# A change to a kernel

A Trainium2 kernel in raw Bass. Each change is traced through the code before it is run; then its result is given, and at the end why.

## The inputs

From the reference program:

~~~python
kernel_name = 'mk_recurrent_d1_jaxref_r2_1e5ea2'
~~~

The reference program's inputs, by name, type and shape:

~~~text
L0_attn_x: float32 [16, 1024, 512]
L0_attn_W_el: float32 [512, 24]
L0_attn_b_el: float32 [24]
L0_attn_W_le: float32 [24, 512]
L0_attn_b_le: float32 [512]
L0_ffn_router_w: float32 [8, 512]
L0_ffn_expert_weights: float32 [8, 512, 512]
~~~

## The kernel

This version passes the check below. Parts that the changes do not touch are left out, as marked.

~~~python
import math
from contextlib import ExitStack
import numpy as np
import concourse.bass as bass
from concourse import mybir
F32 = mybir.dt.float32
F16 = mybir.dt.float16
I32 = mybir.dt.int32
BF16 = mybir.dt.bfloat16
ALU = mybir.AluOpType
ACT = mybir.ActivationFunctionType
AXX = mybir.AxisListType.X
RMAX = bass.bass_isa.ReduceOp.max
P = 128
HALVES = 2
GOLAY_N, GOLAY_R = 24, 12
XS = 1024.0
CS = 16384.0
WS = 16384.0
EPS = 1e-5
INFO_W = 64
GT = 4
U = 4
BLOCKS = (2, 4, 8, 16, 32)
def fourier_constants(E):
    H = E // 2
# ... lines 27 to 37 left out
    C = E // P
# ... lines 39 to 47 left out
    for head in (0, *range(NE - 1, 1, -1)):
        path += [(head, b) for b in range(1, NE if head == 0 else head)]
    return path
def routing_constants(NE, cap, TB):
    path = pair_path(NE)
    head, partner = np.asarray(path).T
    low, high = np.minimum(head, partner), np.maximum(head, partner)
# ... lines 55 to 64 left out
def build(nc, x_in, W_el, b_el, W_le, b_le, router_w, experts, consts, out):
    B, S, E = x_in.shape
    NE = experts.shape[0]
    N = B * S
    T = N // P
    C = E // P
    H = E // 2
    CH = H // P
    Q = H // 2
    TB = U * GT
    R = T // TB
    assert R == NE and Q == P
    NL = NE + GOLAY_N
# ... lines 78 to 83 stand in the diff
    XR = NX // U
# ... lines 85 to 92 stand in the diff
    info_dram = nc.dram_tensor("token_info", (N, INFO_W), F32, kind="Internal").ap()
    info_tiles = info_dram.rearrange("(t p) w -> p t w", p=P)
# ... lines 95 to 98 left out
    with ctx:
        def sb(name, shape, dt=F32):
            return ctx.enter_context(nc.sbuf_tensor(name, shape, dt))
        def sem(name):
            return ctx.enter_context(nc.semaphore(name))
        w_hi = sb("w_hi", [P, NE, C, E], F16)
        w_lo = sb("w_lo", [P, NE, C, E], F16)
        arena = sb("arena", [P, 12288])
# ... lines 107 to 119 left out
        avg = sb("avg", [P, P])
# ... lines 121 to 134 stand in the diff
        rsc = sb("rsc", [P, 8, NE, TB])
# ... lines 136 to 165 left out
        psum = ctx.enter_context(nc.psum_tensor("banks", [P, 8, 512], F32))
# ... lines 167 to 183 left out
        diff = arena[:, 0:NE * CH * E].rearrange("p (s c e) -> p s c e", s=NE, c=CH)
        raw = arena[:, NE * CH * E:NE * CH * E + LH * C * E].rearrange("p (s c e) -> p s c e", s=LH, c=C)
        quart = w_lo[:, :, :, :].rearrange("p s c e -> p (s c e)").bitcast(F32).rearrange("p (s c e) -> p s c e", s=NE, c=CH)
        scr = w_hi[:, :, :, :].rearrange("p s c e -> p (s c e)").bitcast(F32)
# ... lines 188 to 195 left out
        wle = scr[0:96, 5120:5120 + E]
        wlpm = scr[0:96, 5632:5632 + E]
        wlh = scr[0:96, 6144:6144 + E // 2].bitcast(BF16)
# ... lines 199 to 205 stand in the diff
        (m1, m2, mx1, mx2, zs, d2, e2, p1, p2, den, w1, w2, nlow, nhigh, fix, kmax, kmin,
         slotf) = (rsm[:, i] for i in range(18))
        oh12, ux12 = rsc[:, 2:4], rsc[:, 6:8]
        p12, w12 = (rsm[:, i:i + 2] for i in (7, 10))
        tokTf = latT[:, 0, 0:2 * P].rearrange("p (h t) -> p h t", h=2)
        to_tile = latT[:, 1, 0:2 * NT].rearrange("p (h t) -> p h t", h=2)
        onehot = xT4[:, :, :, :].rearrange("p b c n -> p (b c n)")[:, 0:T * 2 * NE].rearrange(
            "p (t s e) -> p t s e", s=2, e=NE)
        info_bits = info[:, :, 16:64].bitcast(BF16).rearrange("p t (g c) -> p t g c", g=3)
        def two(t, i):
            return t[:, i:i + 2 * E].rearrange("p (s e) -> p s e", s=2)
        def two16(t, i):
            return t[:, i:i + E].bitcast(F16).rearrange("p (s e) -> p s e", s=2)
        x2 = xb[:, 0:U * E].rearrange("p (s e) -> p s e", s=U)
        raw2, uv2, o2, ysb2, s2, sg2 = (two(xb, U * E + 2 * E * i) for i in range(6))
        yp2 = raw2[:, :, H:E]
        t2, z2, g2 = (two(arena, 2 * E * i) for i in range(3))
        NB = 2 * C + 1
        HB = NB * P // 2
        part_at = (6 * E, 6 * E + HB, 17 * E, 18 * E)
        turn_at = (6 * E + 2 * HB, 6 * E + 3 * HB, 19 * E, 20 * E)
        parts = [arena[:, a:a + (HB if r < 2 else E)].bitcast(F16) for r, a in enumerate(part_at)]
        facing = [arena[:, a:a + (HB if r < 2 else E)].bitcast(F16).rearrange("p (m n) -> p m n", n=P) for r, a in enumerate(turn_at)]
        hi4, lo4 = [t[:, 0:E] for t in parts], [t[:, E:2 * E] for t in parts]
        bits2 = [t[:, 2 * E:2 * E + 96].bitcast(BF16) for t in parts[0:2]]
        hl4 = [t[:, 0:2 * C].rearrange("p (v c) n -> p v c n", v=2) for t in facing]
        bT2 = [t[0:96, 2 * C].bitcast(BF16) for t in facing[0:2]]
        acc2 = two(arena, 11 * E)
        ebuf = arena[:, 13 * E:(13 + U) * E].rearrange("p (s e) -> p s e", s=U)
        v, at = {}, 0
        for name, m in (("st", 12), ("mv", 4), ("ve", 2), ("sd", 2), ("r0", 2), ("rt", 2), ("mu", 5), ("cnt", 5), ("ly", 5),
                        ("D", 1), ("wD", 1), ("a", 1), ("b", 1), ("arg", C), ("ph", C), ("s1", C), ("q1", C), ("q2", C)):
# ... lines 238 to 241 left out
        def sems(names):
# ... lines 243 to 250 stand in the diff
        far_stored = sem("far_stored")
        c_mm, c_copied, c_lo_ready, m_mm, wel_ready, m_copied, rt_mm, wcat_raw, wmean_mm, wcat_ready, wle_ready = sems(
            "c_mm c_copied c_lo_ready m_mm wel_ready m_copied rt_mm wcat_raw wmean_mm wcat_ready wle_ready")
        norm_ready, norm_red, norm_root, wsc_ready, wpm_ready, whi_ready, wsum_ready, wlo_ready = sems(
            "norm_ready norm_red norm_root wsc_ready wpm_ready whi_ready wsum_ready wlo_ready")
        sort_init, iota_ready = sems("sort_init iota_ready")
        t1_done, t1_copied, mm1_done, latT_copied, back_done, lat_copied = sems(
            "t1_done t1_copied mm1_done latT_copied back_done lat_copied")
        stats_ready, aggr_ready, var_ready, sd_ready, newton, rstd_ready = sems(
            "stats_ready aggr_ready var_ready sd_ready newton rstd_ready")
        route_a, route_c, route_d, dx_ready, exp_ready, corr_ready, bits_copied = sems(
            "route_a route_c route_d dx_ready exp_ready corr_ready bits_copied")
# ... lines 263 to 269 stand in the diff
        ld_x2 = [sem(f"ld_x2_{i}") for i in range(U)]
        ld_e = [sem(f"ld_e{i}") for i in range(U)]
        stored = [sem(f"stored{i}") for i in range(2)]
        extra_stored = [sem(f"extra_stored{i}") for i in range(2)]
        inf_init, gidx_ready, sidx_ready, raw_ready, uv_ready, hi_ready, split_ready = sems(
            "inf_init gidx_ready sidx_ready raw_ready uv_ready hi_ready split_ready")
        coef_mul, coef_sum, coef_ready, x_done, x_scaled, acc_init, acc_ready = sems("coef_mul coef_sum coef_ready x_done x_scaled acc_init acc_ready")
        turned = [sem(f"turned{i}") for i in range(2)]
        uvT_done, hl_ready = sems("uvT_done hl_ready")
        split_seen, bits_seen, y_seen, sum_seen = sems("split_seen bits_seen y_seen sum_seen")
        bits_in, pad_ready, e_done, t_ready, z_ready, g_ready, y_done, y_copied, s_ready, sg_ready, o_ready = sems(
            "bits_in pad_ready e_done t_ready z_ready g_ready y_done y_copied s_ready sg_ready o_ready")
        yp_ready = sem("yp_ready")
        TURN = (0, 1, 3, 5)
        block = ctx.enter_context(nc.Block())
        def after(eng, s, v):
# ... lines 286 to 302 stand in the diff
            with eng.Fori(XR + 1, MR - 1) as i:
                for k in range(U):
                    step(i, k)
# ... lines 306 to 315 left out
        def parts_free(eng, i, k):
            if extra(i) or (first_main(i) and k < 2):
                after(eng, uvT_done, i * U + k - 3)
            else:
# ... lines 320 to 327 stand in the diff
                after(sp, t1_done, GT * ((i - 1) * U + k + 1))
# ... lines 329 to 335 stand in the diff
            sp.dma_start(rtr, router_w).then_inc(ld_router, 16)
            load(0, 0)
            sp.dma_start(cst[:, :], consts).then_inc(ld_cst, 16)
            sp.dma_start(welraw, W_el.rearrange("(c p) n -> p c n", p=P)).then_inc(ld_small, 16)
            sp.dma_start(bel[:, :], b_el.partition_broadcast(P)).then_inc(ld_small, 16)
            load(0, 1)
            sp.wait_ge(zeroed, 1)
            for g in range(3):
                sp.dma_start(wle[32 * g:32 * g + GOLAY_N, :], W_le).then_inc(ld_small, 16)
                sp.dma_start(wle[32 * g + GOLAY_N:32 * g + GOLAY_N + 1, :], b_le.rearrange("(a e) -> a e", a=1)).then_inc(ld_small, 16)
            load_expert(0)
            load_expert(1)
            load(0, 2)
            load(0, 3)
            sp.wait_ge(ld_cst, 16)
# ... lines 351 to 375 stand in the diff
                sp.sem_inc(split_seen, 1)
                sp.wait_ge(bits_in, m + 1)
                sp.sem_inc(bits_seen, 1)
                if first_main(i) and k < 2:
                    sp.wait_ge(x_done, NX - 4 + k + 1)
                else:
                    sp.wait_ge(y_done, m - 1)
                sp.sem_inc(y_seen, 1)
                sp.dma_start_transpose(facing[b], parts[b]).then_inc(turned[b], 16)
            def extra_sum(i, k):
                m = (i - XR) * U + k
                if not first_main(i):
                    sp.wait_ge(t_ready, m - U + 1)
                    sp.sem_inc(sum_seen, 1)
                which = sp.value_load(tile_exp[0:1, 2, bass.ds(m, 1)], min_val=0, max_val=NX - 1)
                sp.dma_start(ebuf[:, k], extra_dram[bass.ds(which, 1)].rearrange("o p e -> p (o e)")).then_inc(ld_e[k], 16)
            def step(i, k, last=False):
                if not (last and k + 2 >= U):
                    turn_main(*at(i, k, 2))
                    extra_sum(*at(i, k, 2))
# ... lines 396 to 407 left out
        def _(pool):
            G = nc.gpsimd
# ... lines 410 to 414 left out
            G.memset(wle, 0.0).then_inc(zeroed, 1)
            G.memset(wcat[:, :, :], 0.0).then_inc(zeroed, 1)
            G.memset(avg[:, :], 1.0 / E)
            G.memset(ones[:, :], 1.0).then_inc(ones_ready, 1)
# ... lines 419 to 423 left out
            G.tensor_copy(ident_h[:, :], ident[:, :]).then_inc(ident_ready, 1)
            G.iota(tok[:, 1, :], pattern=[[P, TB]], base=-P * TB, channel_multiplier=1).then_inc(iota_ready, 1)
            link(G.memset(info[:, :, :], 0.0))
            G.memset(info_bits[:, :, :, GOLAY_N:GOLAY_N + 1], 1.0).then_inc(info_init, 1)
            def halves(e):
# ... lines 429 to 460 stand in the diff
            for h in range(2):
                pool.indirect_dma_start(out=tokT[:, h], out_offset=None, in_=pair_tokens,
                                        in_offset=bass.IndirectOffsetOnAxis(ap=trow[:, h:h + 1], axis=1)).then_inc(rows_loaded, 16)
            pool.wait_ge(info_stored, 16 * R)
# ... lines 465 to 494 left out
            def step(i, k, last=False):
                m, j, b = (i - XR) * U + k, i * U + k, k % 2
                pool.wait_ge(sg_ready, m + 1)
                if not (first_main(i) and k < 2):
                    pool.wait_ge(stored[b], 16 * ((i - XR) * (U // 2) + k // 2))
                G.tensor_tensor(o2[:, b], sg2[:, b], x2[:, k], ALU.add).then_inc(o_ready, 1)
                if not (last and k + 2 >= U):
                    main_coef(*at(i, k, 2))
                pool.wait_ge(sidx_ready, m + 1)
                if not last:
                    pool.wait_ge(gidx_ready, j + U + 1)
                pool.wait_ge(o_ready, m + 1)
                pool.sem_inc(o_seen, 1)
                if not last:
                    gather(k)
                scatter_out(k)
            for k in range(U):
# ... lines 512 to 517 stand in the diff
            main_coef(XR, 0)
            main_coef(XR, 1)
            main_rounds(pool, step)
            for b in range(2):
                pool.wait_ge(stored[b], 16 * (T // 2))
        @block.scalar
        def _(act):
            def turn_copy(i, k, q):
# ... lines 526 to 529 left out
                nc.scalar.activation(xT4[:, k % 2, :, q * P:(q + 1) * P], psum[:, TURN[q]].rearrange("p (c n) -> p c n", c=C),
                                     ACT.Copy).then_inc(t1_copied, 1)
            def norm(e):
# ... lines 533 to 542 stand in the diff
                turn_copy(0, 0, q)
# ... lines 544 to 548 left out
            nc.scalar.activation(v["q2"], v["ph"], ACT.Sin, scale=0.5).then_inc(act_setup, 1)
# ... lines 550 to 560 left out
            nc.scalar.activation(msb, psum[:, 2, 0:C * GOLAY_N].rearrange("p (c n) -> p c n", c=C), ACT.Copy,
                                 scale=1.0 / CS).then_inc(m_copied, 1)
            act.wait_ge(rt_mm, 1)
# ... lines 564 to 575 stand in the diff
                after(act, back_done, g - 1)
                nc.scalar.activation(latT[:, k % 2], psum[:, 2], ACT.Copy).then_inc(latT_copied, 1)
# ... lines 578 to 581 left out
            def bits_copy(n):
                act.wait_ge(corr_ready, n + 1)
                after(act, info_stored, 16 * n)
                for c in range(3):
                    last = nc.scalar.activation(info_bits[:, :, c, 0:GOLAY_N], bits.rearrange("p n t -> p t n"), ACT.Copy)
                last.then_inc(bits_copied, 1)
            def info_store(n):
# ... lines 589 to 600 stand in the diff
                latT_copy(i, k)
# ... lines 602 to 635 stand in the diff
                parts_free(act, i, k)
                nc.scalar.activation(bits2[b], inf2[:, k, 16:64].bitcast(BF16), ACT.Copy).then_inc(bits_in, 1)
            def gather_index(i, k):
                nc.scalar.activation(gidx[:, k:k + 1], tile_tok[:, bass.ds(i * U + k, 1)], ACT.Copy).then_inc(gidx_ready, 1)
            def high_part(i, k):
# ... lines 641 to 643 left out
                nc.scalar.activation(hi4[ring(i, k)], uv2[:, b], ACT.Copy, scale=inf2[:, k, 1:2]).then_inc(hi_ready, 1)
            def turned_copy(n):
                act.wait_ge(uvT_done, n + 1)
                after(act, x_done, n - 3)
                nc.scalar.activation(hl4[n % 4], psum[:, n % 2].bitcast(F16).rearrange("p (v c n) -> p v c n", v=2, c=C),
                                     ACT.Copy).then_inc(hl_ready, 1)
# ... lines 650 to 663 left out
            def step(i, k, last=False):
                m, b = (i - XR) * U + k, k % 2
                if not (last and k + 2 >= U):
                    high_part(*at(i, k, 2))
                act.wait_ge(y_done, m + 1)
                if not (first_main(i) and k < 2):
                    act.wait_ge(s_ready, m - 1)
                nc.scalar.activation(ysb2[:, b, Q:E], psum[:, 2 + b, Q:E], ACT.Copy, scale=1.0 / (XS * CS)).then_inc(y_copied, 1)
                act.wait_ge(z_ready, m + 1)
                if not (first_main(i) and k < 2):
                    act.wait_ge(sg_ready, m - 1)
                nc.scalar.activation(g2[:, b], z2[:, b], ACT.Silu, bias=inf2[:, k, 2:3]).then_inc(g_ready, 1)
                if not (last and k + 2 >= U):
                    bits_part(*at(i, k, 2))
                if not first_main(i):
                    act.wait_ge(stored[b], 16 * ((i - XR - 1) * (U // 2) + k // 2 + 1))
                nc.scalar.activation(sidx[:, k:k + 1], tile_tok[:, bass.ds(i * U + k, 1)], ACT.Copy).then_inc(sidx_ready, 1)
                if not last:
                    gather_index(i + 1, k)
# ... lines 683 to 694 left out
        def _(dve):
# ... lines 696 to 793 left out
            V.tensor_tensor(wcat[:, CH:C, NE:NL], msb[:, 0:CH], msb[:, CH:C], ALU.subtract).then_inc(wcat_raw, 1)
            dve.wait_ge(wmean_mm, 1)
            V.tensor_tensor(wcat[:, :, 0:NL], wcat[:, :, 0:NL], psum[:, 4, 0:NL].unsqueeze(1).broadcast_to([P, C, NL]),
                            ALU.subtract).then_inc(wcat_ready, 1)
            def scales():
                dve.wait_ge(norm_root, 1)
                link(V.tensor_scalar(norm_all[:, :], norm_all[:, :], 1e-18, None, ALU.max))
                link(V.reciprocal(wscale[:, :, 0], norm_all[:, :]))
                V.tensor_scalar(unscale[:, :], norm_all[:, :], 0.5 / (XS * WS), None, ALU.mult)
# ... lines 803 to 818 stand in the diff
                ins = V.bn_stats(st6[:, k * GT + q], xbuf[:, k, q])
                if q == GT - 1:
# ... lines 821 to 832 stand in the diff
                def first():
# ... lines 834 to 841 left out
                def factor():
                    dve.wait_ge(newton, 4 * i + 3)
# ... lines 844 to 850 stand in the diff
                return a.rearrange("p n t -> p t n")
# ... lines 852 to 855 left out
            def tiles_of(i, k):
                return [lambda q=q: stat(i, k, q) for q in range(GT)]
            def choose(n, beside=NONE):
                lk = chain(route_a, 12 * n)
# ... lines 860 to 880 left out
                V.tensor_tensor(d2, m2, m1, ALU.subtract).then_inc(dx_ready, 1)
# ... lines 882 to 888 left out
                V.tensor_tensor(pairs[:, :, :], each(kmax, NQ), along(key_c, NQ), ALU.is_equal).then_inc(pairs_ready, 1)
            def weigh(n, beside=NONE):
                lk = chain(route_c, 8 * n)
                dve.wait_ge(exp_ready, n + 1)
# ... lines 893 to 901 stand in the diff
                lk(V.tensor_scalar(den, den, 1e-6, None, ALU.add), beside[4])
# ... lines 903 to 909 stand in the diff
            def place(n, buf, earlier, beside=NONE):
                lk = chain(route_d, 5 * n)
                totals = psum[:, 7, 0:NQ * TB].rearrange("p (q t) -> p q t", q=NQ)
                within = psum[:, 6, 0:NQ * TB].rearrange("p (q t) -> p q t", q=NQ)
                dve.wait_ge(rank_mm, n + 1)
                V.tensor_scalar(tokf[:, :], tokf[:, :], float(P * TB), None, ALU.add)
                lk(V.tensor_tensor(totals[:, :, 0], totals[:, :, 0], used[:, :], ALU.add), beside[0])
                lk(V.tensor_tensor_scan(ranks.rearrange("p q t -> p (q t)"), carry_c, psum[:, 7, 0:NQ * TB], 0.0,
                                        ALU.mult, ALU.add), beside[1])
                V.tensor_copy(used[:, :], ranks[:, :, TB - 1])
                lk(V.tensor_tensor(slots[:, :, :], within, ranks[:, :, :], ALU.add), beside[2])
                lk(V.tensor_tensor(slots[:, :, :], slots[:, :, :], pairs[:, :, :], ALU.mult), beside[3])
                lk(V.tensor_reduce(slotf, over(slots), AXX, ALU.add))
# ... lines 923 to 980 stand in the diff
            V.memset(tcmp[:, NQ:NQ + 1], 0.0)
# ... lines 982 to 1007 left out
            low = 0
            high = NE - 1
            for head in range(NE - 1, 1, -1):
                V.tensor_copy(before[:, high:high + head - 1], end[:, low:low + head - 1])
                low, high = high, high + head - 1
# ... lines 1013 to 1020 left out
            V.tensor_tensor(live, before, base, ALU.is_le)
# ... lines 1022 to 1040 stand in the diff
            link(V.scalar_tensor_tensor(tokTf[:, 1], iota_c, tsel[:, 1, 2:3], tokTf[:, 1], ALU.is_lt, ALU.mult))
            V.scalar_tensor_tensor(tokTf[:, 1], iota_c, tsel[:, 1, 1:2], tokTf[:, 1], ALU.is_ge, ALU.mult).then_inc(rows_float, 1)
            dve.wait_ge(toks_mm, 1)
            V.tensor_copy(tile_tok[:, :], psum[:, 5, 0:NT]).then_inc(tiles_ready, 1)
            def halves_of(i, k):
                n, b = i * U + k, k % 2
                dve.wait_ge(ld_x2[k], 32 * (i + 1))
                after(dve, hi_ready, n - 1)
                if extra(i) or first_main(i):
                    after(dve, split_ready, n - 1)
                V.tensor_tensor(raw2[:, b, 0:H], x2[:, k, 0:H], x2[:, k, H:E], ALU.add).then_inc(raw_ready, 1)
                V.tensor_tensor(uv2[:, b, H:E], x2[:, k, 0:H], x2[:, k, H:E], ALU.subtract)
                dve.wait_ge(raw_ready, n + 1)
                V.scalar_tensor_tensor(uv2[:, b, 0:Q], raw2[:, b, 0:Q], inf2[:, k, 0:1], raw2[:, b, Q:H], ALU.subtract, ALU.add)
                V.tensor_tensor(uv2[:, b, Q:H], raw2[:, b, 0:Q], raw2[:, b, Q:H], ALU.subtract).then_inc(uv_ready, 1)
            def low_part(i, k):
                n, b = i * U + k, k % 2
                dve.wait_ge(hi_ready, n + 1)
                parts_free(dve, i, k)
                V.scalar_tensor_tensor(lo4[ring(i, k)], uv2[:, b], inf2[:, k, 1:2], hi4[ring(i, k)], ALU.mult,
                                       ALU.subtract).then_inc(split_ready, 1)
# ... lines 1062 to 1081 left out
            def step(i, k, last=False):
# ... lines 1083 to 1117 left out
                dve.wait_ge(s_ready, m + 1)
                V.tensor_tensor(sg2[:, b], s2[:, b], g2[:, b], ALU.mult).then_inc(sg_ready, 1)
# ... lines 1120 to 1132 stand in the diff
        @block.tensor
        def _(pe):
            mm = nc.tensor.matmul
# ... lines 1136 to 1172 left out
            pe.wait_ge(c_lo_ready, 2)
            pe.wait_ge(wcat_ready, 1)
            def logits(i, k):
# ... lines 1176 to 1178 left out
                for c in range(C):
                    last = mm(psum[:, 2], wcat[:, c], xT4[:, k % 2, c], start=(c == 0), stop=(c == C - 1))
                last.then_inc(mm1_done, 1)
# ... lines 1182 to 1188 stand in the diff
                                               ident[0:NL, 0:NL])
                last.then_inc(back_done, 1)
            def rank(n):
                pe.wait_ge(pairs_ready, n + 1)
# ... lines 1193 to 1213 stand in the diff
            for v_, col in enumerate((tsel[:, 0, 2:3], tsel[:, 0, 3:4], tslot[:, 0:1])):
                last = mm(psum[0:1, 1, v_ * P:(v_ + 1) * P], col, ident[:, :], start=True, stop=True)
# ... lines 1216 to 1219 left out
            for h in range(2):
# ... lines 1221 to 1228 stand in the diff
                    wh = w_hi[:, bass.ds(e, 1), c].rearrange("p o n -> p (o n)")
                    wl = w_lo[:, bass.ds(e, 1), c].rearrange("p o n -> p (o n)")
# ... lines 1231 to 1242 left out
            def extra_step(n):
                k = n % U
                if n + 1 < NX:
# ... lines 1246 to 1251 stand in the diff
                which = [pe.value_load(tile_exp[0:1, c, bass.ds(m, 1)], min_val=0, max_val=NE - 1) for c in range(2)]
                hi, lo = hl4[b][:, 0], hl4[b][:, 1]
# ... lines 1254 to 1258 left out
                expert(psum[:, 4 + b], b, which[0]).then_inc(e_done, 1)
# ... lines 1260 to 1263 left out
                expert(psum[:, 6 + b], b, which[1]).then_inc(e_done, 1)
# ... lines 1265 to 1268 left out
                for c in range(C):
# ... lines 1270 to 1275 left out
                    end = mm(ys, lo[:, c], fh, start=False, stop=(c == C - 1))
                end.then_inc(y_done, 1)
# ... lines 1278 to 1283 stand in the diff
def kernel(**inputs):
# ... lines 1285 to 1293 left out
    experts = arrays["in_L0_ffn_expert_weights"].shape[0]
# ... lines 1295 to 1302 left out
~~~

## The check

Each version is built for the chip and then run in the instruction-level simulator with its race detector on. The run must end, and the outputs must be finite and agree with the reference within bounds. A version can fail by a data race, a semaphore race, a deadlock, NaN or inf, wrong values, a read of memory that it has not written, or a refusal by the build. The simulator fills memory that was never written with NaN and refuses most reads of bytes that still belong to an earlier tile.

## Change 1, to the kernel above

~~~diff
--- before.py
+++ after.py
@@ -78,6 +78,7 @@
     LH = 2
     NQ = NE * (NE - 1) // 2
     PATH = pair_path(NE)
+    EXPERT_ORDER = (*range(1, NE), 0)
     NX = NQ
     NT = NX + T
     assert NX % U == 0 and T % U == 0 and T == P
@@ -85,8 +86,6 @@
     MR = NT // U
     TROWS = NQ * T + 2 * P
     FILLS = 3
-    NL_E = 2
-    NP_E = NE - NL_E
     x_rows = x_in.rearrange("b s e -> (b s) e")
     out_rows = out.rearrange("b s e -> (b s) e")
     x_tiles = x_rows.rearrange("(t p) e -> p t e", p=P)
@@ -121,14 +120,13 @@
         norm2 = sb("norm2", [P, NE])
         norm_all = sb("norm_all", [P, NE])
         wscale = sb("wscale", [P, NE, 2])
-        wsc = sb("wsc", [P, 1, 2])
         unscale = sb("unscale", [P, NE])
         bel = sb("bel", [P, GOLAY_N])
         info = sb("info", [P, TB, INFO_W])
         lat = sb("lat", [P, NL, TB])
         latT = sb("latT", [P, 2, GT * P])
         st6 = sb("st6", [P, TB, 6])
-        mv1 = sb("mv1", [P, TB, 2])
+        dev = sb("dev", [P, 4, TB])
         rt1 = sb("rt1", [P, 4, TB])
         rstd = sb("rstd", [P, TB])
         mean4 = sb("mean4", [P, TB])
@@ -199,7 +197,6 @@
         wlr = scr[0:96, 6656:6656 + E]
         wlm = scr[0:96, 7168:7168 + E // 2].bitcast(BF16)
         cqf = scr[:, 7680:7680 + H].rearrange("p (s q) -> p s q", s=2)
-        late = scr[:, 4096:4096 + NL_E * C * E].rearrange("p (s c e) -> p s c e", s=NL_E, c=C)
         xb = xbuf[:, :, :, :].rearrange("p u t e -> p (u t e)")
         lg = lat[:, 0:NE]
         eq, sc, oh1, oh2, l2, ex, dl, ux = (rsc[:, i] for i in range(8))
@@ -243,8 +240,7 @@
             return [sem(x) for x in names.split()]
         ld_x01, ld_cst, ld_small, ld_router = sems("ld_x01 ld_cst ld_small ld_router")
         ld_w = [sem(f"ld_w{i}") for i in range(LH)]
-        ld_late = [sem(f"ld_late{i}") for i in range(NL_E)]
-        norm_late, late_ready = sems("norm_late late_ready")
+        pool_halves, live_ready, marks_ready = sems("pool_halves live_ready marks_ready")
         ld_x = [sem(f"ld_x{i}") for i in range(U)]
         dch, pch, d_ready, act_setup, filt_ready = sems("vector_chain pool_chain d_ready act_setup filt_ready")
         ident_ready, ones_ready, info_init, zeroed = sems("ident_ready ones_ready info_init zeroed")
@@ -263,7 +259,7 @@
         pairs_ready, rank_mm, slot_ready, info_ready, info_stored = sems(
             "pairs_ready rank_mm slot_ready info_ready info_stored")
         scattered = [sem(f"scattered{b}") for b in range(2)]
-        slot_seen, latT_seen, o_seen = sems("slot_seen latT_seen o_seen")
+        o_seen = sem("o_seen")
         wdiff_ready, wadd_ready = sems("wdiff_ready wadd_ready")
         rows_ready, rows_loaded, rows_float, exps_mm, toks_mm, diag_ready, spread_mm, tiles_ready = sems(
             "rows_ready rows_loaded rows_float exps_mm toks_mm diag_ready spread_mm tiles_ready")
@@ -286,17 +282,12 @@
             if isinstance(v, int) and v <= 0:
                 return
             eng.wait_ge(s, v)
-        def rounds(eng, count, step, head=1):
-            for i in range(head):
+        def rounds(step):
+            for i in range(R):
                 for k in range(U):
-                    step(i, k)
-            with eng.Fori(head, count - 1) as i:
-                for k in range(U):
-                    step(i, k)
-            for k in range(U):
-                step(count - 1, k, last=True)
+                    step(i, k, last=(i == R - 1))
         def turned_early(i, k):
-            return isinstance(i, int) and i == 0 and k == 0
+            return i == 0 and k == 0
         def main_rounds(eng, step):
             for k in range(U):
                 step(XR, k)
@@ -320,8 +311,6 @@
                 eng.wait_ge(turned[k % 2], turns_before(i, k))
         def at(i, k, ahead):
             return i + (k + ahead) // U, (k + ahead) % U
-        def later_than_first(i):
-            return not (isinstance(i, int) and i == 0)
         @block.sync
         def _(sp):
             def load(i, k):
@@ -329,7 +318,9 @@
                 after(sp, stats_ready, (i - 1) * U + k + 1)
                 sp.dma_start(xbuf[:, k], x_tiles[:, bass.ds((i * U + k) * GT, GT), :]).then_inc(ld_x[k], 16)
             def load_expert(e):
-                after(sp, wpm_ready, e - LH + 1)
+                if e == LH:
+                    sp.wait_ge(pool_halves, 1)
+                after(sp, wpm_ready, e - LH)
                 after(sp, norm_ready, e - LH + 1)
                 sp.dma_start(raw[:, e % LH], experts[e].rearrange("(c p) o -> p c o", p=P)).then_inc(ld_w[e % LH], 16)
             sp.dma_start(x01, x_rows[0:2, :].rearrange("n e -> (n e)").partition_broadcast(P)).then_inc(ld_x01, 16)
@@ -351,25 +342,17 @@
             table = pair_tokens.rearrange("(p h r) c -> p h (r c)", p=P, h=FILLS)
             for h in range(FILLS):
                 sp.dma_start(table[:, h], cst[:, 0:TROWS // FILLS].bitcast(I32)).then_inc(far_stored, 16)
-            sp.wait_ge(wle_ready, 1)
-            sp.wait_ge(c_lo_ready, 2)
-            sp.wait_ge(wcat_ready, 1)
-            for j in range(NL_E):
-                sp.dma_start(late[:, j], experts[NP_E + j].rearrange("(c p) o -> p c o", p=P)).then_inc(ld_late[j], 16)
             load(1, 0)
-            load_expert(2)
             load(1, 1)
             load(1, 2)
+            load_expert(2)
+            load(1, 3)
             load_expert(3)
-            load(1, 3)
-            load_expert(4)
-            load(2, 0)
-            load_expert(5)
-            for k in range(1, U):
-                load(2, k)
-            with sp.Fori(3, R) as i:
+            for i in range(2, R):
                 for k in range(U):
                     load(i, k)
+                    if k == 1 and i + 2 < NE:
+                        load_expert(i + 2)
             def turn_main(i, k):
                 m, b = (i - XR) * U + k, k % 2
                 sp.wait_ge(split_ready, i * U + k + 1)
@@ -429,32 +412,23 @@
                 w = raw[:, e % LH]
                 pool.wait_ge(ld_w[e % LH], 16 * (e // LH + 1))
                 G.tensor_tensor(diff[:, e], w[:, 0:CH], w[:, CH:C], ALU.subtract).then_inc(wdiff_ready, 1)
-                pool.wait_ge(wdiff_ready, e + 1)
+                pool.wait_ge(wdiff_ready, 1)
                 pool.wait_ge(norm_ready, e + 1)
                 G.tensor_tensor(w[:, 0:CH], w[:, 0:CH], w[:, CH:C], ALU.add).then_inc(wadd_ready, 1)
-                pool.wait_ge(wadd_ready, e + 1)
+                pool.wait_ge(wadd_ready, 1)
                 G.tensor_tensor(quart[:, e, 0], w[:, 0], w[:, 1], ALU.add)
-                G.tensor_tensor(quart[:, e, 1], w[:, 0], w[:, 1], ALU.subtract).then_inc(wpm_ready, 1)
+                G.tensor_tensor(quart[:, e, 1], w[:, 0], w[:, 1], ALU.subtract).then_inc(pool_halves, 1)
             def scatter(i, buf):
                 pool.wait_ge(slot_ready, i + 1)
-                pool.sem_inc(slot_seen, 1)
                 for t in range(TB):
                     pool.indirect_dma_start(
                         out=pair_slots, out_offset=bass.IndirectOffsetOnAxis(ap=slot[:, buf, t:t + 1], axis=0),
                         in_=tok[:, buf, t:t + 1], in_offset=None).then_inc(scattered[buf], 16)
             pool.wait_ge(wcat_ready, 1)
-            for e in range(NP_E - 1):
-                halves(e)
-            pool.wait_ge(norm_ready, NP_E)
-            pool.wait_ge(norm_late, NL_E)
-            G.partition_all_reduce(norm_all[:, :], norm2[:, :], P, RMAX).then_inc(norm_red, 1)
-            halves(NP_E - 1)
+            halves(0)
             pool.wait_ge(far_stored, 16 * FILLS)
-            with pool.Fori(0, R - 2, 2) as i:
-                scatter(i, 0)
-                scatter(i + 1, 1)
-            scatter(R - 2, 0)
-            scatter(R - 1, 1)
+            for i in range(R):
+                scatter(i, i % 2)
             for b in range(2):
                 pool.wait_ge(scattered[b], 16 * T // 2)
             pool.wait_ge(rows_ready, 1)
@@ -512,6 +486,7 @@
                 pool.wait_ge(gidx_ready, k + 1)
                 gather(k)
             pool.wait_ge(tiles_ready, 3)
+            pool.wait_ge(live_ready, 1)
             extra_coef(0)
             for n in range(NX):
                 extra_prepare(n)
@@ -533,10 +508,6 @@
                 act.wait_ge(ld_w[e % LH], 16 * (e // LH + 1))
                 nc.scalar.activation(w_lo[:, e].bitcast(BF16), raw[:, e % LH], ACT.Square,
                                      accum_out=norm2[:, e:e + 1]).then_inc(norm_ready, 1)
-            def late_norm(j):
-                act.wait_ge(ld_late[j], 16)
-                nc.scalar.activation(w_lo[:, NP_E + j].bitcast(BF16), late[:, j], ACT.Square,
-                                     accum_out=norm2[:, NP_E + j:NP_E + j + 1]).then_inc(norm_late, 1)
             act.wait_ge(d_ready, 1)
             nc.scalar.activation(v["sd"], v["ve"], ACT.Sqrt).then_inc(act_setup, 1)
             for q in range(GT):
@@ -564,12 +535,9 @@
             nc.scalar.activation(wcat[:, :, 0:NE], psum[:, 4, H:H + C * NE].rearrange("p (c n) -> p c n", c=C),
                                  ACT.Copy).then_inc(m_copied, 1)
             norm(1)
-            def high(e, scale):
-                parts = w_hi[:, bass.ds(e, 1)].rearrange("p o c n -> p (o c) n")
-                nc.scalar.activation(parts[:, 0:CH], quart[:, bass.ds(e, 1)].rearrange("p o c n -> p (o c) n"), ACT.Copy,
-                                     scale=scale[:, 1:2])
-                nc.scalar.activation(parts[:, CH:C], diff[:, bass.ds(e, 1)].rearrange("p o c n -> p (o c) n"), ACT.Copy,
-                                     scale=scale[:, 0:1]).then_inc(whi_ready, 1)
+            def high(e):
+                nc.scalar.activation(w_hi[:, e, 0:CH], quart[:, e], ACT.Copy, scale=wscale[:, e, 1:2])
+                nc.scalar.activation(w_hi[:, e, CH:C], diff[:, e], ACT.Copy, scale=wscale[:, e, 0:1]).then_inc(whi_ready, 1)
             def latT_copy(i, k):
                 g = i * U + k
                 act.wait_ge(mm1_done, g + 1)
@@ -589,12 +557,9 @@
                 act.wait_ge(info_ready, n + 1)
                 act.wait_ge(bits_copied, n + 1)
                 act.dma_start(info_tiles[:, bass.ds(n * TB, TB), :], info[:, :, :]).then_inc(info_stored, 16)
-            NORM_AT = {(0, 3): 2, (1, 0): 3, (1, 1): 4, (1, 2): 5}
-            LATE_AT = {(0, 1): 0, (0, 2): 1}
-            def step1(i, k, last=False):
+            NORM_AT = {(0, 2): 2, (1, 0): 3, (2, 0): 4, (3, 0): 5, (4, 0): 6, (5, 0): 7}
+            def step1(i, k, last):
                 ahead = not (last and k + 1 >= U)
-                later = later_than_first(i)
-                head = isinstance(i, int) and i < 2
                 if ahead and not turned_early(i, k):
                     turn_copy(*at(i, k, 1), 0)
                     turn_copy(*at(i, k, 1), 1)
@@ -602,34 +567,30 @@
                 if ahead and not turned_early(i, k):
                     turn_copy(*at(i, k, 1), 2)
                     turn_copy(*at(i, k, 1), 3)
-                if head and (i, k) in LATE_AT:
-                    late_norm(LATE_AT[i, k])
-                if head and (i, k) in NORM_AT:
+                if i >= 2 and k == 0:
+                    info_store(i - 2)
+                if (i, k) in NORM_AT:
                     norm(NORM_AT[i, k])
-                if head and (i, k) == (1, 3):
-                    act.wait_ge(norm_red, 1)
-                    nc.scalar.activation(norm_all[:, :], norm_all[:, :], ACT.Sqrt).then_inc(norm_root, 1)
-                if later and k == 1:
+                if i >= 1 and k == 1:
                     exps(i - 1)
-                    bits_copy(i - 1)
                 if k == 2:
                     act.wait_ge(var_ready, i + 1)
                     nc.scalar.activation(rt1[:, 1], rt1[:, 0], ACT.Sqrt).then_inc(sd_ready, 1)
-                if not head and k == 0:
-                    info_store(i - 2)
-                if not head and k == 3:
-                    act.wait_ge(wpm_ready, NP_E)
-                    act.wait_ge(late_ready, NL_E)
-                    act.wait_ge(wsc_ready, i)
-                    high(i - 2, wsc[:, 0])
+                    if i >= 1:
+                        bits_copy(i - 1)
             act.wait_ge(info_init, 1)
-            rounds(act, R, step1, head=2)
+            rounds(step1)
             info_store(R - 2)
+            act.wait_ge(norm_red, 1)
+            nc.scalar.activation(norm_all[:, :], psum[:, 2, 0:NE], ACT.Sqrt, scale=float(E)).then_inc(norm_root, 1)
             exps(R - 1)
             bits_copy(R - 1)
-            high(NE - 2, wscale[:, NE - 2])
-            high(NE - 1, wscale[:, NE - 1])
             info_store(R - 1)
+            act.wait_ge(pool_halves, 1)
+            act.wait_ge(wpm_ready, NE - 1)
+            act.wait_ge(wsc_ready, 1)
+            for e in EXPERT_ORDER:
+                high(e)
             def bits_part(i, k):
                 b = k % 2
                 act.wait_ge(ld_x2[k], 32 * (i + 1))
@@ -803,16 +764,20 @@
                 V.tensor_scalar(wscale[:, :, 1], wscale[:, :, 0], WS / 2, None, ALU.mult)
                 link(V.tensor_scalar(wscale[:, :, 0], wscale[:, :, 0], WS, None, ALU.mult))
                 dve.sem_inc(wsc_ready, 1)
-            def scale_of(e):
-                V.tensor_copy(wsc[:, :, :], wscale[:, bass.ds(e, 1), :]).then_inc(wsc_ready, 1)
-            def low_sums(e, scale):
-                lo, hi = (t[:, bass.ds(e, 1), 0:CH].rearrange("p o c n -> p (o c) n") for t in (w_lo, w_hi))
-                dve.wait_ge(whi_ready, e + 1)
-                V.scalar_tensor_tensor(lo, quart[:, bass.ds(e, 1)].rearrange("p o c n -> p (o c) n"), scale[:, 1:2], hi, ALU.mult,
+            def low_sums(n):
+                e = EXPERT_ORDER[n]
+                dve.wait_ge(whi_ready, n + 1)
+                V.scalar_tensor_tensor(w_lo[:, e, 0:CH], quart[:, e], wscale[:, e, 1:2], w_hi[:, e, 0:CH], ALU.mult,
                                        ALU.subtract).then_inc(wsum_ready, 1)
-            def low_differences(e):
+            def low_differences(n):
+                e = EXPERT_ORDER[n]
+                dve.wait_ge(wsum_ready, n + 1)
                 V.scalar_tensor_tensor(w_lo[:, e, CH:C], diff[:, e], wscale[:, e, 0:1], w_hi[:, e, CH:C], ALU.mult,
                                        ALU.subtract).then_inc(wlo_ready, 1)
+            def low_parts(n):
+                if n + 1 < NE:
+                    low_sums(n + 1)
+                low_differences(n)
             def stat(i, k, q):
                 if q == 0:
                     dve.wait_ge(ld_x[k], 16 * (i + 1))
@@ -821,12 +786,15 @@
                     ins.then_inc(stats_ready, 1)
             def deviations(i):
                 dve.wait_ge(stats_ready, U * (i + 1))
-                V.tensor_copy(rt1[:, 3], st6[:, :, 0])
-                for t in range(TB):
-                    last = V.bn_aggr(mv1[:, t], st6[:, t])
-                last.then_inc(aggr_ready, 1)
-                dve.wait_ge(aggr_ready, i + 1)
-                V.tensor_scalar(rt1[:, 0], mv1[:, :, 1], EPS, None, ALU.add).then_inc(var_ready, 1)
+                mean_e, sq_e, mean_o, sq_o = (st6[:, :, c] for c in (1, 2, 4, 5))
+                V.tensor_tensor(dev[:, 0], mean_e, mean_o, ALU.subtract)
+                V.tensor_tensor(dev[:, 1], sq_e, sq_o, ALU.add)
+                V.tensor_tensor(dev[:, 2], mean_e, mean_o, ALU.add).then_inc(aggr_ready, 1)
+                dve.wait_ge(aggr_ready, 2 * i + 1)
+                V.scalar_tensor_tensor(dev[:, 3], dev[:, 0], 0.25, dev[:, 0], ALU.mult, ALU.mult)
+                V.tensor_scalar(dev[:, 1], dev[:, 1], 1.0 / E, EPS, ALU.mult, ALU.add).then_inc(aggr_ready, 1)
+                dve.wait_ge(aggr_ready, 2 * i + 2)
+                V.tensor_tensor(rt1[:, 0], dev[:, 1], dev[:, 3], ALU.add).then_inc(var_ready, 1)
             NONE = [None] * (U - 1) * GT
             def newton_steps(i):
                 ve, sd, r0, rt = (rt1[:, c] for c in range(4))
@@ -844,7 +812,7 @@
                     V.tensor_scalar(rt, rt, -0.5, 1.5, ALU.mult, ALU.add).then_inc(newton, 1)
                 def final():
                     dve.wait_ge(newton, 4 * i + 4)
-                    V.tensor_scalar(mean4[:, :], mv1[:, :, 0], 4.0, None, ALU.mult)
+                    V.tensor_scalar(mean4[:, :], dev[:, 2], 2.0, None, ALU.mult)
                     V.tensor_tensor(rstd[:, :], r0, rt, ALU.mult).then_inc(rstd_ready, 1)
                 return [first, square, product, factor, final]
             def over(a):
@@ -893,9 +861,7 @@
                 V.tensor_reduce(zs, over(ex), AXX, ALU.add)
                 after(dve, info_stored, 16 * n)
                 V.tensor_copy(info[:, :, 0], mean4[:, :])
-                V.tensor_scalar(info[:, :, 1], rstd[:, :], XS, None, ALU.mult)
-                lk(V.tensor_tensor(ux12, oh12, unscale[:, :].unsqueeze(1).unsqueeze(3).broadcast_to([P, 2, NE, TB]), ALU.mult),
-                   beside[0])
+                lk(V.tensor_scalar(info[:, :, 1], rstd[:, :], XS, None, ALU.mult), beside[0])
                 lk(V.reciprocal(p1, zs), beside[1])
                 lk(V.tensor_tensor(p2, e2, p1, ALU.mult), beside[2])
                 lk(V.tensor_tensor(den, p1, p2, ALU.add), beside[3])
@@ -903,7 +869,7 @@
                 lk(V.reciprocal(den, den))
                 lk(V.tensor_tensor(w12, p12, each(den, 2), ALU.mult))
                 V.tensor_tensor(p12, p12, w12, ALU.mult)
-                lk(V.tensor_tensor(ux12, ux12, w12.unsqueeze(2).broadcast_to([P, 2, NE, TB]), ALU.mult))
+                lk(V.tensor_tensor(ux12, oh12, w12.unsqueeze(2).broadcast_to([P, 2, NE, TB]), ALU.mult))
                 V.tensor_tensor(info[:, :, 2], p1, p2, ALU.add)
                 V.tensor_tensor(info[:, :, 8:8 + NE].rearrange("p t e -> p e t"), ux12[:, 0], ux12[:, 1],
                                 ALU.add).then_inc(info_ready, 1)
@@ -923,58 +889,43 @@
                 after(dve, scattered[buf], 16 * TB * earlier)
                 V.tensor_copy(tok[:, buf, :], tokf[:, :])
                 V.tensor_copy(slot[:, buf, :], slotf).then_inc(slot_ready, 1)
-            def late_halves(j):
-                w, e = late[:, j], NP_E + j
-                dve.wait_ge(ld_late[j], 16)
+            def halves(e):
+                w = raw[:, e % LH]
+                dve.wait_ge(ld_w[e % LH], 16 * (e // LH + 1))
                 link(V.tensor_tensor(diff[:, e], w[:, 0:CH], w[:, CH:C], ALU.subtract))
-                dve.wait_ge(norm_late, j + 1)
+                dve.wait_ge(norm_ready, e + 1)
                 link(V.tensor_tensor(w[:, 0:CH], w[:, 0:CH], w[:, CH:C], ALU.add))
                 V.tensor_tensor(quart[:, e, 0], w[:, 0], w[:, 1], ALU.add)
-                V.tensor_tensor(quart[:, e, 1], w[:, 0], w[:, 1], ALU.subtract).then_inc(late_ready, 1)
-            def step1(i, k, buf, earlier, last=False):
-                later = later_than_first(i)
-                if later and k == 0:
+                V.tensor_tensor(quart[:, e, 1], w[:, 0], w[:, 1], ALU.subtract).then_inc(wpm_ready, 1)
+            def step1(i, k, last):
+                following = NONE if last else tiles_of(i + 1, 0)
+                if i >= 1 and k == 0:
                     choose(i - 1, beside=tiles_of(i, 1) + tiles_of(i, 2) + tiles_of(i, 3))
-                following = NONE if last else tiles_of(i + 1, 0)
                 if k == 1:
-                    if not (isinstance(i, int) and i < 2):
-                        scale_of(i - 2)
-                    if not later:
+                    if i == 0:
                         for tile in tiles_of(i, 1) + tiles_of(i, 2) + tiles_of(i, 3):
                             tile()
                     deviations(i)
-                if later and k == 2:
-                    place(i - 1, buf, earlier, beside=following)
-                if not later and k == 2:
-                    late_halves(0)
+                    if i + 2 < NE:
+                        halves(i + 2 if i else 1)
+                if i >= 1 and k == 2:
+                    place(i - 1, (i - 1) % 2, (i - 1) // 2, beside=following)
                 if k == 3:
-                    if isinstance(i, int) and i == 1:
-                        scales()
-                    if later:
+                    if i >= 1:
                         weigh(i - 1, beside=newton_steps(i))
                     else:
                         for step in following + newton_steps(i):
                             step()
-                        late_halves(1)
-                    if not (isinstance(i, int) and i < 2):
-                        low_sums(i - 2, wsc[:, 0])
+                        halves(2)
             dve.wait_ge(sort_init, 1)
             dve.wait_ge(info_init, 1)
             for tile in tiles_of(0, 0):
                 tile()
-            for i in range(3):
-                for k in range(U):
-                    step1(i, k, (i + 1) % 2, (i - 1) // 2)
-            with dve.Fori(1, R // 2 - 1) as j:
-                for k in range(U):
-                    step1(2 * j + 1, k, 0, j)
-                for k in range(U):
-                    step1(2 * j + 2, k, 1, j)
-            for k in range(U):
-                step1(R - 1, k, 0, R // 2 - 1, last=True)
+            rounds(step1)
             choose(R - 1)
             place(R - 1, 1, R // 2 - 1)
             weigh(R - 1)
+            scales()
             count, end, start, tile_of, base, within, before, live, again = (tq[:, c] for c in range(9))
             dve.wait_ge(slot_ready, R)
             V.memset(tvals[:, 0, 0], 1.0)
@@ -1022,19 +973,25 @@
             link(V.tensor_tensor(count, to_tile[:, 0, 0:NX], iota_c[:, 0:NX], ALU.mult))
             V.tensor_reduce(tslot[:, :], count, AXX, ALU.max).then_inc(diag_ready, 1)
             link(V.scalar_tensor_tensor(live, within, 0.0, live, ALU.is_gt, ALU.mult))
-            low_sums(NE - 2, wscale[:, NE - 2])
-            low_sums(NE - 1, wscale[:, NE - 1])
-            dve.wait_ge(wsum_ready, NE)
-            for e in range(NE):
-                low_differences(e)
-            dve.wait_ge(wlo_ready, NE)
+            low = 0
+            for partners in range(NE - 1, 0, -1):
+                mine = live[:, low:low + partners]
+                last = V.tensor_tensor(mine, mine, unscale[:, 1:1 + partners], ALU.mult)
+                low += partners
+            last.then_inc(live_ready, 1)
+            low_sums(0)
+            for c in range(NE // 2):
+                low_parts(c)
             V.memset(acc2[:, 1], 0.0).then_inc(acc_init, 1)
             dve.wait_ge(exps_mm, 1)
             V.tensor_copy(tile_exp[:, :, :], psum[0:1, 1, 0:3 * P].rearrange("o (v t) -> o v t", v=3)).then_inc(tiles_ready, 1)
             dve.wait_ge(spread_mm, 1)
             V.tensor_tensor(onehot, psum[:, 3, 0:2 * P].rearrange("p (s t) -> p t s", s=2).unsqueeze(3).broadcast_to([P, T, 2, NE]),
                             iota_c[:, 0:NE].unsqueeze(1).unsqueeze(1).broadcast_to([P, T, 2, NE]),
-                            ALU.is_equal).then_inc(tiles_ready, 1)
+                            ALU.is_equal).then_inc(marks_ready, 1)
+            dve.wait_ge(marks_ready, 1)
+            V.tensor_tensor(onehot, onehot, unscale[:, :].unsqueeze(1).unsqueeze(1).broadcast_to([P, T, 2, NE]),
+                            ALU.mult).then_inc(tiles_ready, 1)
             dve.wait_ge(rows_loaded, 32)
             link(V.tensor_copy(tokTf[:, :, :], tokT[:, :, :]))
             V.scalar_tensor_tensor(tokTf[:, 0], iota_c, tend[:, 0:1], tokTf[:, 0], ALU.is_lt, ALU.mult)
@@ -1120,13 +1077,12 @@
             dve.wait_ge(tiles_ready, 3)
             V.memset(parts[0][:, 2 * E + 96:2 * E + P], 0.0)
             V.memset(parts[1][:, 2 * E + 96:2 * E + P], 0.0).then_inc(pad_ready, 1)
-            halves_of(0, 0)
-            low_part(0, 0)
-            halves_of(0, 1)
-            low_part(0, 1)
-            halves_of(0, 2)
-            low_part(0, 2)
+            for k in range(3):
+                halves_of(0, k)
+                low_part(0, k)
+                low_parts(NE // 2 + k)
             halves_of(0, 3)
+            low_parts(NE - 1)
             for n in range(NX):
                 extra_step(n)
             main_rounds(dve, step)
@@ -1182,7 +1138,6 @@
             def turn_back(i, k):
                 pe.wait_ge(latT_copied, i * U + k + 1)
                 after(pe, lat_copied, i)
-                pe.sem_inc(latT_seen, 1)
                 for q in range(GT):
                     t = k * GT + q
                     last = nc.tensor.transpose(psum[:, 4, t * NL:(t + 1) * NL], latT[0:NL, k % 2, q * P:(q + 1) * P],
@@ -1193,21 +1148,23 @@
                 onehot = pairs.rearrange("p q t -> p (q t)")
                 mm(psum[:, 6, 0:NQ * TB], nbefore[:, :], onehot, start=True, stop=True)
                 mm(psum[:, 7, 0:NQ * TB], ones[:, :], onehot, start=True, stop=True).then_inc(rank_mm, 1)
-            def step1(i, k, last=False):
+            def step1(i, k, last):
                 ahead = not (last and k + 1 >= U)
                 nxt = at(i, k, 1)
                 if ahead and not turned_early(i, k):
                     turn(*nxt, 0)
                     turn(*nxt, 1)
                 logits(i, k)
-                if later_than_first(i) and k == 2:
+                if i >= 1 and k == 2:
                     rank(i - 1)
                 if ahead and not turned_early(i, k):
                     turn(*nxt, 2)
                     turn(*nxt, 3)
                 turn_back(i, k)
             pe.wait_ge(sort_init, 1)
-            rounds(pe, R, step1)
+            rounds(step1)
+            pe.wait_ge(norm_ready, NE)
+            mm(psum[:, 2, 0:NE], avg[:, :], norm2[:, :], start=True, stop=True).then_inc(norm_red, 1)
             rank(R - 1)
             pe.wait_ge(diag_ready, 1)
             pe.wait_ge(t1_copied, T)
@@ -1221,8 +1178,6 @@
                 last = mm(psum[:, 5, 0:NT], tokTf[:, h], to_tile[:, h], start=(h == 0), stop=(h == 1))
             last.then_inc(toks_mm, 1)
             pe.wait_ge(tiles_ready, 3)
-            pe.wait_ge(wsum_ready, NE)
-            pe.wait_ge(wlo_ready, NE)
             def expert(ps, r, e):
                 hi, lo = hl4[r][:, 0], hl4[r][:, 1]
                 for c in range(C):
@@ -1246,6 +1201,7 @@
                     turn_extra(n + 1)
                 after(pe, x_scaled, n - U + 1)
                 pe.wait_ge(hl_ready, n + 1)
+                pe.wait_ge(wlo_ready, min(n + 1, NE - 1))
                 expert(psum[:, 4 + k], k, PATH[n][1]).then_inc(x_done, 1)
             def step(i, k, last=False):
                 m, b = (i - XR) * U + k, k % 2
@@ -1278,6 +1234,7 @@
             turn_extra(0)
             for n in range(NX):
                 extra_step(n)
+            pe.wait_ge(wlo_ready, NE)
             main_rounds(pe, step)
 _INS = ["L0_attn_x", "L0_attn_W_el", "L0_attn_b_el", "L0_attn_W_le", "L0_attn_b_le", "L0_ffn_router_w",
         "L0_ffn_expert_weights"]
~~~

### Trace

1. Hunks in order.
- `EXPERT_ORDER = (1..NE-1, 0)`; `NL_E`, `NP_E` and `late` go.
- Buffers: `wsc` and `mv1` go, `dev` `[P,4,TB]` comes.
- Semaphores: late ones go; `pool_halves`, `live_ready`, `marks_ready` come.
- `rounds` is fully unrolled for the R rounds; `turned_early` is simplified.
- SP: expert loads are respread, with new waits in `load_expert`.
- Pool: only `halves(0)`, no all-reduce; the scatter loop is unrolled.
- ACT: `NORM_AT` covers experts 2..7; the norm root reads PSUM bank 2; all `high(e)` come after the rounds.
- DVE: `halves(1..7)`, hand-made variance in `dev`, `scales()` after the rounds, `live` and `onehot` multiplied by `unscale`, low parts split into four before `acc_init` and four among the first extra tiles.
- PE: `avg` matmul into bank 2; `wlo_ready` waits move into `extra_step`.

2. Sizes. Q == P gives H = 256, E = 512, C = 4, CH = 2. T == P = 128 and TB = 16 give R = NE = 8. NQ = 28. The arena is 12288 floats = 24E. `diff` is 0..16E and `raw` is 16E..24E.

3. Can the expert loads deadlock or overwrite? Experts 0 and 1 fill both `raw` slots.
- `load_expert(2)` waits `pool_halves` 1, set by Pool's last read of slot 0, and `norm_ready` 1.
- `load_expert(3)` waits `wpm_ready` 1, which is DVE `halves(1)` at (0,1). `load_expert(4)` waits 2, which is `halves(2)` at (0,3).
- `norm(2)` blocks ACT at (0,2). Expert 2 is issued after `load(1,2)`, which needs stats 3 and `t1_done` 12. Both come from steps no later than (0,1), so no cycle forms.
- For a middle trip, expert 5 goes out after `load(3,1)`, with `wpm_ready` 3 from `halves(3)` at (1,1). The last, expert 7, needs `halves(5)` at (3,1). `wpm_ready` ends at 7, matching ACT's `NE - 1`.

4. Is `quart` safe against `norm`? `quart[e]` is 2*512*4 = 4096 bytes and shares exactly the bytes of `w_lo[:, e]`, into which `norm(e)` dumps its squares. `halves(e)` writes `quart` only after `dve.wait_ge(norm_ready, e + 1)`, which closes it.

5. Variance. `aggr_ready` gains 2 per round, with waits at 2i+1 and 2i+2. `dev[:, 0..2]` are written under the first and used after it; `dev[:,3]` and the new `dev[:,1]` are used after the second. Even and odd means with sums of squares give (sq_e+sq_o)/E + (difference)²/4, the right combination. `mean4` = 2*(mean_e+mean_o) = 4*mean.

6. Norm on PE. `avg` holds 1/E and ACT scales by `float(E)`, so the root sees a sum over partitions where a max stood. `unscale` and `wscale` both derive from it, so the scaling stays consistent. Bank 2 was last read by `latT_copy`, and the last `turn_back` waits for `latT_copied`, so that bank is free. Removing `pe.sem_inc(latT_seen, 1)` removes no wait.

7. Waits at the end: `scales()` needs `norm_root`, which ACT issues before `exps(R-1)` and which needs `norm_red` from PE before `rank(R-1)`. ACT's `high` needs `wsc_ready` 1. DVE's `low_sums(0)` needs `whi_ready` 1. The chain is linear.

8. Low parts by hand. `low_sums(0)` waits `whi_ready` 1. `low_parts(0..3)` run `low_sums(1..4)`, the last waiting `whi_ready` 5, and `low_differences(0..3)`, which read `diff` of experts 1, 2, 3, 4. Still unread by DVE are experts 5, 6, 7, 0.

9. Which arena uses fall on the unread `diff`? `diff[e]` is floats 1024e..1024e+1023, that is 2eE..(2e+2)E.
- HB = 9*128/2 = 576. `parts[0]` is 3072..3647 and `parts[1]` 3648..4223: experts 3 and 4, already read.
- `facing[0]` is 4224..4799: expert 4, read. `facing[1]` is 4800..5375, touching `diff[5]` from 5120. Its copy needs the second turned tile, which needs `split_ready` of `low_part(0, 1)`; `low_parts(4)`, reading `diff[5]`, precedes that on DVE.
- `parts` and `facing` 2 and 3 start at 17E, in `raw`, whose readers are done.

10. `acc2 = two(arena, 11 * E)` covers 11E..13E, so `acc2[:, 1]` is 12E..13E = floats 6144..6655. `diff[6]` begins at 6*1024 = 6144. So `V.memset(acc2[:, 1], 0.0)` zeroes all of `diff[6, 0]`. Has every reader of `diff[6]` finished by then?

11. On DVE the reader is `low_differences(5)`, run in `low_parts(NE // 2 + 1)` after `low_part(0, 1)`, later in program order than the memset. It therefore reads zeros and writes `w_lo[6, 2]` = 0 - `w_hi`, cancelling the high half. In the version before, `dve.wait_ge(wlo_ready, NE)` stood ahead of the memset; that wait is removed.

12. On ACT the reader is `high(6)`, sixth in `EXPERT_ORDER`: `nc.scalar.activation(w_hi[:, e, CH:C], diff[:, e], ...)`, raising `whi_ready` to 6. The highest `whi_ready` that DVE has awaited before the memset is 5. Could another printed wait order them? Between `low_parts(3)` and the memset nothing stands, and `high(6)` waits only for `pool_halves`, `wpm_ready` and `wsc_ready`, none of which depends on the memset. The Trainium skill states that engines run in parallel and synchronise only through semaphores. A DVE write and an ACT read of floats 6144..6655 are thus unordered.

13. Timing makes them close as well. After `whi_ready` 5, DVE runs one sum and one difference and then the memset, while ACT goes straight on to `high(6)`, whose second half reads `diff[6]`.

14. Remaining places. PE's `wlo_ready` wait `min(n + 1, 7)` matches `PATH`, whose first seven partners are 1..7 in `EXPERT_ORDER`; expert 0 is covered by the wait of `NE` before `main_rounds`. `onehot` is multiplied after `marks_ready`, and `tiles_ready` still reaches 3. `live` is scaled under `live_ready`, which Pool awaits; the segments sum to 7+6+...+1 = 28.

15. Weighing. The memset of `acc2[:, 1]` collides with `high(6)` without ordering, which a race detector should report at that point. The later zero read by `low_differences(5)` would also give wrong values, but only at the outputs. The forecast is a data race over `diff[6]`, with wrong values as second choice.

Verdict before the run: it fails with a data race (chance of passing: 4 in 100).

### Result

The version failed with a data race.

~~~text
RaceCondition: Single-core race (core 0)
WRITE(arena) without proper synchronization with prior op READ(arena) which is Activation instruction #247, but this WRITE is only synchronized with Activation instructions through #245.
Prior Instruction I-2178 : ACT Activation out=[dt.float16@w_hi_set+13312:[[16384, 128], [1, 1024]]] in=[dt.float32@arena_set+6144:[[12288, 128], [1, 1024]], 0, dt.float32@wscale_set+12:[[16, 128], [1, 1]], 0] func=ActivationFunctionType.Copy  update:S[whi_ready]++1
Current Instruction I-3992 : DVE Memset out=[dt.float32@arena_set+6144:[[12288, 128], [1, 512]]] mode=Const constant=0  update:S[acc_init]++1
~~~

## Trying a fix

Steps 10 to 12 found it: Activation #247 is the `diff[6]` read in `high(6)`, and DVE's I-3992 is the `acc2[:, 1]` memset at 6144. The memset must follow `low_differences(5)` too, so it belongs after the last `low_parts`, behind `wlo_ready`.

~~~diff
--- before.py
+++ after.py
@@ -983,5 +983,4 @@
             for c in range(NE // 2):
                 low_parts(c)
-            V.memset(acc2[:, 1], 0.0).then_inc(acc_init, 1)
             dve.wait_ge(exps_mm, 1)
             V.tensor_copy(tile_exp[:, :, :], psum[0:1, 1, 0:3 * P].rearrange("o (v t) -> o v t", v=3)).then_inc(tiles_ready, 1)
@@ -1084,4 +1083,6 @@
             halves_of(0, 3)
             low_parts(NE - 1)
+            dve.wait_ge(wlo_ready, NE)
+            V.memset(acc2[:, 1], 0.0).then_inc(acc_init, 1)
             for n in range(NX):
                 extra_step(n)
~~~

By then DVE has awaited `whi_ready` 8, past `high(6)`, and `wlo_ready` 8, past its own reads of `diff`. The early split of the low parts stays. The risk lies in left-out extra steps: another engine could need `acc_init` sooner, or write `ebuf` over `diff[6, 1]` and `diff[7]` unordered. The later `halves_of` signals likely order those writes, so a pass is more likely. Chance of passing: 80 in 100.

The patched version failed with a data race.

~~~text
RaceCondition: Single-core race (core 0)
WRITE(arena) without proper synchronization with prior op READ(arena) which is DVE instruction #806, but this WRITE is only synchronized with DVE instructions through #805.
Prior Instruction I-4057 : DVE TensorScalarPtr wait:S[wsum_ready]>=8 out=[dt.float16@w_lo_set+1024:[[16384, 128], [1, 1024]]] in=[dt.float32@arena_set:[[12288, 128], [1, 1024]], dt.float32@wscale_set:[[16, 128], [1, 1]], dt.float16@w_hi_set+1024:[[16384, 128], [1, 1024]]] op0=AluOpType.mult reverse0=False op1=AluOpType.subtract reverse1=False apply_transpose=False is_tensor_scalar_addr=False is_scalar_tensor_tensor=True is_tensor_tensor_scan=False negate_second_output=False  update:S[wlo_ready]++1
[cut]
~~~

### A second try, on top of the first

The first race is gone; one it hid shows. The prior read, DVE #806, waits for `wsum_ready` 8 and writes `w_lo` from element 1024: `low_differences(7)` of expert 0, reading `diff[0]`, floats 0..1023. The writing instruction is cut from the message. Those floats are `t2`, so it is likely a scratch write of a left-out extra step. `low_parts(7)` issues only #806, so #805 is the last operation of `halves_of(0, 3)`, which raises `uv_ready` to 4. The writer is ordered behind that and no later DVE instruction. The change put `low_parts(NE - 1)` after `halves_of(0, 3)`. The repair must finish every `diff` read before `uv_ready` 4. Swapping the two calls, with the `wlo_ready` wait between, needs no guess at the writer.

~~~diff
--- before.py
+++ after.py
@@ -1081,8 +1081,8 @@
                 low_part(0, k)
                 low_parts(NE // 2 + k)
-            halves_of(0, 3)
             low_parts(NE - 1)
             dve.wait_ge(wlo_ready, NE)
             V.memset(acc2[:, 1], 0.0).then_inc(acc_init, 1)
+            halves_of(0, 3)
             for n in range(NX):
                 extra_step(n)
~~~

Every DVE read of `diff`, expert 0 included, and the `acc2` memset now precede `uv_ready` 4, so the writer ordered behind that signal is ordered behind them. `low_parts(7)` needs nothing from `halves_of(0, 3)`, so no cycle forms. What remains is a left-out writer held by an earlier signal, or values outside the bounds from the new norm. Both seem less likely than a pass. Chance of passing: 80 in 100.

The patched version passed the check.

The pass bears out both orders: the memset behind `diff[6]`'s readers, and `low_differences(7)` ahead of `halves_of(0, 3)`. It does not name the second writer: that the write goes to `t2` in an extra step was a guess, since its line is cut from the message and the extra steps are partly left out. That the repair "must finish every `diff` read before `uv_ready` 4" is too strong: the second message asks only that the read of `diff[0]` come first, and a wait for `wlo_ready` 8 on the writing engine before its write would also do. That the memset "belongs after the last `low_parts`" is stricter than needed as well: `low_differences(5)` is DVE's last reader of `diff[6]`, so a place after it, behind `wlo_ready` 6, would do. The patch cures: the split of the low parts stays, and expert 0's difference now comes before `halves_of(0, 3)`. No run tested these other repairs, and none was on a chip.

## Why change 1 failed

The rule, from the messages and the Trainium skill: engines run in parallel, and only semaphores order them, so a wait on a compute instruction's signal covers that engine's compute up to the signal awaited and nothing after it.

The passing kernel ran `low_sums(NE - 1, wscale[:, NE - 1])`, which awaits `whi_ready` NE and so orders every ACT reader, and then `dve.wait_ge(wlo_ready, NE)`, which covers DVE's own readers, ahead of the memset. DVE's later signals therefore covered `diff[0]` as well. Change 1 took both protections away.

The same rule gives the second fault: a read issued after the signal that a later writer awaits is not covered by it.

A chip would be harmed by the first fault: ACT may read zeros, and by DVE program order `low_differences(5)` reads the zeroed `diff[6, 0]` on every schedule.

The trace in hindsight. The forecast was right. Steps 10 and 12 decided it, and both hold. Step 9 lists the arena uses on unread `diff` but passes over `t2` at floats 0..1023, which lies on `diff[0]`, unread until `low_parts(7)`; the run of the first patch showed a race on those floats. It also passes over `ebuf`, which lies partly on the unread `diff[6, 1]` and `diff[7]`; no message reports a race there. Step 9's claim about the copy into `facing[1]` leans partly on left-out lines. Step 11's zeros, read by `low_differences(5)`, follow from DVE order but were not reached by the first run; the patched version lacks them, since the memset now comes after that read. Step 13's timing remark is a likelihood that the verdict does not need.

To carry over. When a blanket wait is removed so that work can be spread past it, list every buffer that aliases the late work's inputs, and compare the semaphore value awaited, directly or through another engine's signal, before each write to it with the value the last reader raises, then check the late readers on the writing engine itself, and whether the signal that releases a later writer on another engine comes after the last late read.
